# Cross-attention block with feed-forward, then top-2 routed gated expert layer

A Trainium2 kernel in raw Bass, and a series of changes to it. Each change is traced through the code, then its result is given.

The kernel runs 2048 rows of width 256 through cross-attention and a feed-forward part, then sends each row to two of eight gated experts (`T` is 16, `NG` 4, `F` 512, `NS` 39, `NC` 24). During the first part the weight chunks are loaded into four staging places, two in `stage` and two in `xt_area`, and split into high and low parts by the Scalar, Pool and Vector engines. Routing builds one-hot tables, `ohlo` in `xt_area` and `ohs`, `whose` and `weight` in `work`; matmuls into `psR` and `psW` turn them into row indices and weights per slot. An expert pipeline then gathers 128 rows per slot, multiplies with split operands, and scatters with an add, reusing `work` and `xt_area` for `S`, `A`, `Y` and `ATb`. All ordering between engines is by explicit semaphores.

## The inputs

The reference program's inputs, by name, type and shape:

~~~text
x: float32 [2, 1024, 256]
ctx_1024: float32 [2, 64, 256]
L0_xattn_W1: float32 [256, 256]
L0_xattn_b1: float32 [256]
L0_xattn_W2: float32 [256, 256]
L0_xattn_b2: float32 [256]
L0_xattn_gamma: float32 [256]
L0_xattn_beta: float32 [256]
L0_ffn_Wr: float32 [8, 256]
L0_ffn_W1: float32 [8, 1024, 256]
L0_ffn_W2: float32 [8, 256, 512]
~~~

## The kernel

This version passes the check below. Parts that the changes do not touch are left out, as marked.

~~~python
import concourse.bass as bass
from concourse import mybir
from contextlib import ExitStack
def xattn_then_sparse_experts(nc, x, xT, ctx_kv, aW1, aW2, vec_cols, b2, gamma, beta, WrT, eW1, eW2, flat_dram, out):
    f32, f32r, bf16, i32 = mybir.dt.float32, mybir.dt.float32r, mybir.dt.bfloat16, mybir.dt.int32
    ACT = mybir.ActivationFunctionType
    ALU = mybir.AluOpType
    AX = mybir.AxisListType
    P = 128
    N, D = x.shape
    B, U, _ = ctx_kv.shape
    E, _, F2 = eW1.shape
    F = F2 // 2
    KD = D // P
    KF = F // P
    T = N // P
    G = 4
    NG = T // G
    TH = T // B
    TOPK = 2
    Q32 = TOPK * T
    NS = TOPK * T + E - 1
    SCALE = 1.0 / 16.0
    EPS_IN, EPS_LN = 1e-5, 1e-6
# ... lines 25 to 32 left out
    with ctx:
        def sb(name, shape, dt=f32):
            return ctx.enter_context(nc.sbuf_tensor(name, shape, dt))
        def sem(name):
            return ctx.enter_context(nc.semaphore(name))
# ... lines 38 to 98 left out
        eid = sb("eid", [1, NS], i32)
        slotw = sb("slotw", [P, NS])
        gi = sb("gi", [P, NS], i32)
        si = sb("si", [P, NS], i32)
        both = sb("both", [P, T * E], bf16)
        NX = 4
        free = [0]
        zn_flat = zn[:, :, :].rearrange("p t c -> p (t c)")
        def scratch(*dims):
            size = 1
            for d in dims:
                size *= d
            ap = zn_flat[:, free[0]:free[0] + size]
            free[0] += size
            names = "abc"[:len(dims)]
            if len(dims) == 1:
                return ap
            return ap.rearrange(f"p ({' '.join(names)}) -> p {' '.join(names)}", **dict(zip(names, dims)))
# ... lines 117 to 126 left out
        free[0] = NX * D
        ntf, ends, starts = scratch(E), scratch(E), scratch(E)
        tp, nti = scratch(E).bitcast(i32), scratch(E).bitcast(i32)
        posi, hii, loi = (scratch(Q32).bitcast(i32) for _ in range(3))
        pos, lof = scratch(Q32), scratch(Q32)
        ROUND_DOWN = 2 ** 15 - P
        hib = scratch(Q32 // 2).bitcast(bf16)
        wrest = scratch(2, Q32)
        wpart = scratch(3, Q32 // 2).bitcast(bf16)
        old_prob = prob[:, :, :].rearrange("p t u -> p (t u)")
        sval, sk, stok, padg, pads, w01 = (old_prob[:, a * NS:(a + 1) * NS] for a in range(6))
        iota_sq = scratch(NS * Q32 // 2).bitcast(bf16).rearrange("p (s q) -> p s q", s=NS)
        ge = probT[0:1, 0:NS * E].rearrange("p (s e) -> p s e", e=E)
        eidf = probT[0:1, NS * E:NS * E + NS]
        assert free[0] <= 2 * G * D and NS * (E + 1) <= G * P
        ohlo = xt_area[:, :].bitcast(bf16).rearrange("p (q n) -> p q n", q=Q32)
        work_b = work[:, 0:6 * NS * Q32 // 2].bitcast(bf16).rearrange("p (a s q) -> p a s q", a=6, s=NS)
        ohs, whose, weight = work_b[:, 0], work_b[:, 1:3], work_b[:, 3:6]
        at = [NS * Q32 // 2, 0]
        def area(i, n):
            at[i] += n
            return (work, xt_area)[i][:, at[i] - n:at[i]]
        X = zn_flat[:, 0:NX * D].rearrange("p (b c) -> p b c", b=NX)
        S = area(0, 2 * F).rearrange("p (b f) -> p b f", b=2)
        A = area(0, 2 * F).rearrange("p (b f) -> p b f", b=2)
        XTb = work[:, 3 * NS * Q32:3 * NS * Q32 + D].bitcast(bf16).rearrange("p (b k n) -> p b k n", b=2, k=KD)
        Y = area(1, 2 * D).rearrange("p (b c) -> p b c", b=2)
        ATb = area(1, F // 2).bitcast(bf16).rearrange("p (k n) -> p k n", k=KF)
        chunks, frees = [], []
        def w1_chunks(e, free_at):
            for k in range(KD):
                chunks.append((w1_v[:, e, k, :], W1h[:, e, k, :], W1l[:, e, k, :]))
                frees.append(free_at)
        def w2_chunk(e, free_at):
            chunks.append((w2_v[:, e, :, :], W2h[:, e, :, :].rearrange("p k c -> p (k c)"),
                           W2l[:, e, :, :].rearrange("p k c -> p (k c)")))
            frees.append(free_at)
        for e in range(E // 2):
            w1_chunks(e, None)
        for g in range(NG):
            w1_chunks(E // 2 + g, ("qu", g))
            if g > 0:
                w2_chunk(2 * g - 2, ("xs", g - 1))
                w2_chunk(2 * g - 1, ("xs", g - 1))
        w2_chunk(E - 2, ("xs", NG - 1))
        w2_chunk(E - 1, ("xs", NG - 1))
        NC = len(chunks)
        DVE_CHUNKS = (10, 12, 13, 14, 16)
        spare = xt_area[:, :].rearrange("p (b f) -> p b f", b=2)
        MORE = 7
        place = [c % 2 if c < MORE else (2, 3, 1, 0)[(c - MORE) % 4] for c in range(NC)]
        LOAD = (((2,), ()), ((3, 4), ()), ((5,), (6, 7, 8)), ((9,), (10,)), ((11, 12, 13, 14, 15), (16,)))
        ROUND = (((), ()), ((1, 2), (3,)), ((4,), (5,)), ((6,), (7,)), ((8, 9), (10, 11, 12, 13, 14)), ((15,), ()))
        SPLIT = (((), (1, 2)), ((), (3,)), ((4,), (5,)), ((6,), (7, 8, 9)), ((11,), (15,)))
        def rest(table):
            return range(max(c for two in table for one in two for c in one) + 1, NC)
        def staged(c):
            return stage[:, place[c], :] if place[c] < 2 else spare[:, place[c] - 2, :]
        def uses(c):
            return place[:c + 1].count(place[c])
        def before(c):
            return max((d for d in range(c) if place[d] == place[c]), default=None)
        def split_count(c):
            return sum((d in DVE_CHUNKS) == (c in DVE_CHUNKS) for d in range(c + 1))
        with nc.sbuf_tensor("stage", [P, 2, F2], f32) as stage:
            pass
        XTh, XTl = (sb(name, [P, 2, KD, P], f32r) for name in ("XT_high", "XT_low"))
        ATh, ATl = (sb(name, [P, KF, P], f32r) for name in ("AT_high", "AT_low"))
        bank = [ctx.enter_context(nc.psum_tensor(f"bank{i}", [P, 512], f32)) for i in range(8)]
        psH = [bank[0], bank[1]]
        psS, psPT = bank[2], bank[3]
# ... lines 198 to 200 left out
        psX, psA = bank[6], bank[7]
        psC, psR, psW = bank[2], bank[3], bank[5]
        kv_in, aw_in, vec_in, wr_in = sem("kv_in"), sem("aw_in"), sem("vec_in"), sem("wr_in")
        x_in = [sem(f"x_in{g}") for g in range(NG)]
# ... lines 205 to 240 left out
        def bc(ap, shape):
            return ap.broadcast_to(shape)
        def wait_split(eng, c):
            eng.wait_ge(low_dve if c in DVE_CHUNKS else low_pool, split_count(c))
        def wait_place(eng, c):
            if frees[c] is not None:
                what, g = frees[c]
                eng.wait_ge(x1_ok, G * g + G)
                if what == "xs":
                    eng.wait_ge(x1_out[g], 16)
                    eng.wait_ge(flat_ok, G * g + G)
        def split_low(eng, c):
            eng.wait_ge(high_ok, c + 1)
            wait_place(eng, c)
            low = chunks[c][2]
            eng.tensor_tensor(low, staged(c), chunks[c][1].bitcast(f32), ALU.subtract).then_inc(
                low_dve if c in DVE_CHUNKS else low_pool, 1)
        @block.sync
        def _(sp):
            sp.dma_start(kv[:], ctx_kv.rearrange("b u c -> u b c")).then_inc(kv_in, 16)
            def load_x(g):
                ts = slice(g * G, (g + 1) * G)
                sp.dma_start(xs[:, ts, :], x_v[:, ts, :]).then_inc(x_in[g], 16)
            def load_xT(g):
                if g >= 2:
                    sp.wait_ge(score_mm, g - 1)
                sp.dma_start(xTs[:, g % 2, :, :], xT_v[:, :, g * G * P:(g + 1) * G * P]).then_inc(xT_in[g], 16)
            def load_chunk(c):
                if before(c) is not None:
                    wait_split(sp, before(c))
                elif place[c] >= 2:
                    sp.wait_ge(score_mm, NG)
                src = chunks[c][0]
                dst = staged(c)
                if len(src.shape) == 3:
                    dst = dst.rearrange("p (k c) -> p k c", k=KF)
                sp.dma_start(dst, src).then_inc(stage_in[place[c]], 16)
            def store_x1(g):
                ts = slice(G * g, G * g + G)
                sp.wait_ge(x1_ok, G * g + G)
                sp.dma_start(out_v[:, ts, :], xs[:, ts, :]).then_inc(x1_out[g], 16)
            def store_flat(g):
                ts, rs = slice(G * g, G * g + G), slice(G * (g % 2), G * (g % 2) + G)
                sp.wait_ge(flat_ok, G * g + G)
                sp.dma_start(flat_v[:, ts, :], nf[:, rs, :]).then_inc(flat_out[g], 16)
# ... lines 286 to 327 left out
        def _(pool):
# ... lines 329 to 341 left out
            def norm(n, g):
                ts = slice(G * g, G * g + G)
                pool.wait_ge(mv_ok[n], G * g + G)
                nc.gpsimd.tensor_tensor(ve[:, n, ts, :], mv[:, n, :, :], epsr[:, 1 if n in (1, 2) else 0, :, :],
                                        ALU.add).then_inc(ve_ok[n], 1)
                pool.wait_ge(ve_ok[n], g + 1)
                nc.gpsimd.tensor_tensor(rstd[:, n, ts], ve[:, n, ts, 1], mhalf[:], ALU.pow).then_inc(rstd_ok[n], 1)
# ... lines 349 to 356 left out
            def gamma_n(g):
                for j in range(G):
                    r = G * (g % 2) + j
                    pool.wait_ge(n_ok, G * g + j + 1)
                    nc.gpsimd.tensor_tensor(zn[:, r, :], nf[:, r, :], gammaB[:], ALU.mult).then_inc(ng_ok, 1)
            def x_beta(g):
                pool.wait_ge(q_ok, G * g + G)
                for t in range(G * g, G * g + G):
                    nc.gpsimd.tensor_tensor(xs[:, t, :], xs[:, t, :], betaB[:], ALU.add).then_inc(xb_ok, 1)
            norm(0, 0)
            nc.gpsimd.memset(ones3[:], 1.0).then_inc(ones3_ok, 1)
# ... lines 368 to 418 left out
            for a in range(3):
                nc.gpsimd.tensor_tensor(wpart[:, a, :], w, zero[:, 0:Q32], ALU.add).then_inc(wpart_ok, 1)
                pool.wait_ge(wpart_ok, 2 * a + 1)
                if a < 2:
# ... lines 423 to 426 left out
            for a in range(2):
                nc.gpsimd.tensor_tensor(weight[:, a], ohs, bc(wpart[:, a, None, :], (P, NS, Q32)),
                                        ALU.mult).then_inc(weight_pool, 1)
            pool.wait_ge(gi_ok, 1)
            for g in range(NG):
# ... lines 432 to 434 left out
            def gather(s):
                if s >= NX:
                    pool.wait_ge(X_tr, s - NX + 1)
                nc.gpsimd.indirect_dma_start(X[:, s % NX, :], None, flat_dram[:, :],
                                             bass.IndirectOffsetOnAxis(gi[:, s:s + 1], 0)).then_inc(gathered[s % NX], 16)
# ... lines 440 to 442 left out
            for s in range(NS):
# ... lines 444 to 448 left out
                nc.gpsimd.indirect_dma_start(out[:, :], bass.IndirectOffsetOnAxis(si[:, s:s + 1], 0), Y[:, s % 2, :], None,
                                             compute_op=ALU.add).then_inc(scattered, 16)
            pool.wait_ge(scattered, 16 * NS)
        @block.scalar
        def _(act):
            def normalise(n, src, s0, dst, d0, g, done):
                act.wait_ge(nmr_ok[n], g + 1)
                for j in range(G):
                    t = G * g + j
                    nc.scalar.activation(dst[:, d0 + j, :], src[:, s0 + j, :], ACT.Identity,
                                         scale=rstd[:, n, t:t + 1], bias=nmr[:, n, t:t + 1]).then_inc(done, 1)
            def queries(g):
                act.wait_ge(x_in[g], 16)
                normalise(0, xs, G * g, qu, G * g, g, q_ok)
            def exponentials(g):
                act.wait_ge(nb_ok, g + 1)
                if g > 0:
                    act.wait_ge(pT_tr, g)
                b = g // (NG // B)
                for j in range(G):
                    t = G * g + j
                    nc.scalar.activation(prob[:, j, :], psS[:, j * B * U + b * U:j * B * U + (b + 1) * U], ACT.Exp,
                                         scale=r16[:, t:t + 1], bias=nb[:, t:t + 1],
                                         accum_out=zsum[:, t:t + 1]).then_inc(exp_ok, 1)
            def take_prob_t(g):
                act.wait_ge(pT_tr, g + 1)
                if g > 0:
                    act.wait_ge(pv_mm, 2 * g)
                nc.scalar.copy(probT[:], psPT[0:U, :]).then_inc(pT_ok, 1)
            def attention_rows(g):
                if g == 0:
                    act.wait_ge(bb3_in, 48)
                if g >= 2:
                    act.wait_ge(flat_out[g - 2], 16)
                    act.wait_ge(fT_tr, g - 1)
                normalise(1, zn, G * (g % 2), nf, G * (g % 2), g, n_ok)
            def take_n_t(g):
                act.wait_ge(nT_tr, g + 1)
                if g >= 1:
                    act.wait_ge(h_mm, KD * g)
                if g >= 2:
                    act.wait_ge(lg_mm, g - 1)
                for k in range(KD):
                    nc.scalar.copy(nT[:, k, :], psT[k][:]).then_inc(nT_ok, 1)
            def relu(g):
                if g == 0:
                    act.wait_ge(b1_ok, 1)
                else:
                    act.wait_ge(f_mm, 2 * g)
                for k in range(KD):
                    act.wait_ge(h_mm, KD * g + k + 1)
                    nc.scalar.activation(hT[:, k, :], psH[k][:], ACT.Relu, bias=b1f[:, k:k + 1]).then_inc(h_ok, 1)
            def expert_rows(g):
                act.wait_ge(nT_tr, g + 1)
                act.wait_ge(ng_ok, G * g + G)
                normalise(3, xs, G * g, nf, G * (g % 2), g, flat_ok)
            def take_f_t(g):
                act.wait_ge(fT_tr, g + 1)
                if g + 1 < NG:
                    act.wait_ge(h_mm, KD * (g + 2))
                else:
                    act.wait_ge(lg_mm, NG - 1)
                for k in range(KD):
                    nc.scalar.copy(nT[:, k, :], psT[k][:]).then_inc(fT_ok, 1)
            def split_high(c):
                act.wait_ge(stage_in[place[c]], 16 * uses(c))
                nc.scalar.copy(chunks[c][1], staged(c)).then_inc(high_ok, 1)
            act.wait_ge(kT_tr, 1)
# ... lines 517 to 520 left out
            for i in range(NG + 2):
# ... lines 522 to 527 left out
                if i <= NG:
                    for c in ROUND[i][0]:
                        split_high(c)
                if i + 1 < NG:
                    queries(i + 1)
                if i >= 2:
                    expert_rows(i - 2)
                    if i > NG:
                        for c in ROUND[i][0]:
                            split_high(c)
                    take_f_t(i - 2)
                if i < NG:
                    attention_rows(i)
                if i + 1 < NG:
                    exponentials(i + 1)
                for c in ROUND[i][1]:
                    split_high(c)
            for c in rest(ROUND):
                if c == NC - 2:
                    act.wait_ge(dm_ok, 1)
                    nc.scalar.activation(ex[:], dm[:], ACT.Exp).then_inc(ex_ok, 1)
                split_high(c)
            act.wait_ge(low_dve, len(DVE_CHUNKS))
            act.wait_ge(low_pool, NC - len(DVE_CHUNKS))
            def take_xt(s, b, early=False):
                act.wait_ge(X_tr, s + 1)
                if not early:
                    act.wait_ge(val_mm, s - 1)
                ps = psX[:, 0:D].rearrange("p (k n) -> p k n", k=KD)
                nc.scalar.copy(XTh[:, b, :, :], ps).then_inc(XTh_ok, 1)
                nc.scalar.copy(XTb[:, b, :, :], ps).then_inc(XTb_ok, 1)
            def silu(s, b, early=False):
                act.wait_ge(gate_mm, s + 1)
                if not early:
                    act.wait_ge(A_ok, s - 1)
                nc.scalar.activation(S[:, b, :], psG[b][:], ACT.Silu).then_inc(silu_ok, 1)
            def take_at(s, first=False):
                act.wait_ge(A_tr, s + 1)
                if not first:
                    act.wait_ge(y_mm, s)
                ps = psA[:].rearrange("p (k n) -> p k n", k=KF)
                nc.scalar.copy(ATh[:], ps).then_inc(ATh_ok, 1)
                nc.scalar.copy(ATb[:], ps).then_inc(ATb_ok, 1)
            def weigh(s, b, early=False):
                act.wait_ge(y_mm, s + 1)
                if not early:
                    act.wait_ge(scattered, 16 * (s - 1))
                nc.scalar.activation(Y[:, b, :], psY[b][:, 0:D], ACT.Copy, scale=slotw[:, bass.ds(s, 1)]).then_inc(Y_ok, 1)
            take_xt(0, 0, True)
            silu(0, 0, True)
# ... lines 578 to 580 left out
            take_xt(2, 0)
            act.wait_ge(slotw_ok, 1)
            weigh(0, 0, True)
            silu(2, 0)
# ... lines 585 to 604 left out
        def _(dve):
# ... lines 606 to 614 left out
            def norm_stats(n, g, src, s0):
                if g > 0:
                    dve.wait_ge(mv_ok[n], G * g)
                for j in range(G):
                    nc.vector.bn_stats(st[:, n, j, :], src[:, s0 + j, :]).then_inc(stats_d[n], 1)
                dve.wait_ge(stats_d[n], G * g + G)
                if g > 0:
                    dve.wait_ge(ve_ok[n], g)
                for j in range(G):
                    nc.vector.bn_aggr(mv[:, n, j, :], st[:, n, j, :]).then_inc(mv_ok[n], 1)
            def maxima(g):
                ts, b = slice(G * g, G * g + G), g // (NG // B)
                dve.wait_ge(score_mm, g + 1)
                sc = psS[:, :].rearrange("p (t u) -> p t u", t=G)[:, :, b * U:(b + 1) * U]
                nc.vector.reduce_max(mx[:, ts], sc, AX.X).then_inc(mx_ok, 1)
                dve.wait_ge(mx_ok, g + 1)
                dve.wait_ge(r16_ok, g + 1)
                nc.vector.scalar_tensor_tensor(out=nb[:, ts], in0=mx[:, ts], scalar=-1.0, in1=r16[:, ts],
                                               op0=ALU.mult, op1=ALU.mult).then_inc(nb_ok, 1)
            def attended(g):
# ... lines 635 to 641 left out
                for j in range(G):
# ... lines 643 to 645 left out
                    nc.vector.scalar_tensor_tensor(out=zn[:, r, :], in0=psO[j // 2][:, (j % 2) * D:(j % 2 + 1) * D],
                                                   scalar=rz[:, t:t + 1], in1=qu[:, t, :],
                                                   op0=ALU.mult, op1=ALU.add).then_inc(z_ok, 1)
                dve.wait_ge(z_ok, G * g + G)
                norm_stats(1, g, zn, G * (g % 2))
            def ffn_sum(g):
                for j in range(G):
                    t, r = G * g + j, G * (g % 2) + j
                    dve.wait_ge(ng_ok, t + 1)
                    if j % 2 == 0:
                        dve.wait_ge(f_mm, 2 * g + j // 2 + 1)
                    nc.vector.tensor_tensor(qu[:, t, :], psO[j // 2][:, (j % 2) * D:(j % 2 + 1) * D], zn[:, r, :],
                                            ALU.add).then_inc(u_ok, 1)
                dve.wait_ge(u_ok, G * g + G)
                norm_stats(2, g, qu, G * g)
            def after_attention(g):
                dve.wait_ge(rstd_ok[2], g + 1)
                for t in range(G * g, G * g + G):
                    nc.vector.scalar_tensor_tensor(out=qu[:, t, :], in0=qu[:, t, :], scalar=ve[:, 2, t, 0:1],
                                                   in1=gammaB[:], op0=ALU.subtract, op1=ALU.mult).then_inc(v_ok, 1)
                dve.wait_ge(v_ok, G * g + G)
                dve.wait_ge(xb_ok, G * g + G)
                for t in range(G * g, G * g + G):
                    nc.vector.scalar_tensor_tensor(out=xs[:, t, :], in0=qu[:, t, :], scalar=rstd[:, 2, t:t + 1],
                                                   in1=xs[:, t, :], op0=ALU.mult, op1=ALU.add).then_inc(x1_ok, 1)
                dve.wait_ge(x1_ok, G * g + G)
                norm_stats(3, g, xs, G * g)
            def take_logits(g):
                dve.wait_ge(lg_mm, g + 1)
                nc.vector.tensor_copy(lg[:, G * g:G * g + G, :],
                                      psH[1][:, :].rearrange("p (t n) -> p t n", t=G)[:, :, 0:E]).then_inc(lg_ok, 1)
            def x_stats(g):
                dve.wait_ge(x_in[g], 16)
                norm_stats(0, g, xs, G * g)
            x_stats(0)
            dve.wait_ge(vec_in, 48)
            nc.vector.tensor_tensor(bb[:, 0, :], rows[0:1, 0, :], rows[0:1, 1, :], ALU.add).then_inc(bb_d, 1)
            for a in range(3):
                dve.wait_ge(bb_d, 2 * a + 1)
# ... lines 685 to 693 left out
            dve.wait_ge(b1_mm, 1)
            nc.vector.tensor_tensor(b1f[:], psH[0][:, 0:KD], cols[:, 2, :], ALU.add).then_inc(b1_ok, 1)
            for i in range(NG + 3):
                if i >= 3:
# ... lines 698 to 713 left out
            n = [0]
            def link(ins):
                n[0] += 1
                ins.then_inc(step, 1)
                dve.wait_ge(step, n[0])
            v = nc.vector
            TE = (P, T, E)
# ... lines 721 to 724 left out
            for c in range(TOPK):
# ... lines 726 to 728 left out
                link(v.tensor_tensor(pick[:], pick[:], prioB, ALU.mult))
                link(v.reduce_max(pmax[:, c, :], pick[:], AX.X))
                link(v.tensor_tensor(oh[:, c, :, :], bc(pmax[:, c, :, None], TE), prioB, ALU.is_equal))
                if c == 0:
                    link(v.scalar_tensor_tensor(out=lg2[:], in0=oh[:, 0, :, :], scalar=-3e38, in1=lg[:],
                                                op0=ALU.mult, op1=ALU.add))
            v.tensor_tensor(dm[:], m12[:, 1, :], m12[:, 0, :], ALU.subtract).then_inc(dm_ok, 1)
            v.tensor_tensor(both[:].rearrange("p (t e) -> p t e", t=T), oh[:, 0, :, :], oh[:, 1, :, :], ALU.add).then_inc(both_ok, 1)
            dve.wait_ge(count_mm, 1)
            dve.wait_ge(ex_ok, 1)
            v.tensor_scalar(den[:], ex[:], 1.0, None, ALU.add).then_inc(step, 1)
            n[0] += 1
            link(v.tensor_copy(totE[:], psC[:, T * E:2 * T * E].rearrange("p (t e) -> p e t", t=T)))
            v.reciprocal(wts[:, 0, :], den[:]).then_inc(step, 1)
            n[0] += 1
            link(v.tensor_tensor_scan(incl[:].rearrange("p e t -> p (e t)"), first0[:].rearrange("p e t -> p (e t)"),
                                      totE[:].rearrange("p e t -> p (e t)"), 0.0, ALU.mult, ALU.add))
            v.tensor_tensor(wts[:, 1, :], ex[:], wts[:, 0, :], ALU.mult).then_inc(wts_ok, 1)
            v.tensor_scalar(tp[:], incl[:, :, T - 1], float(P - 1), None, ALU.add).then_inc(step, 1)
            n[0] += 1
            link(v.tensor_tensor(excl[:], incl[:], totE[:], ALU.subtract))
            link(v.tensor_scalar(nti[:], tp[:], ROUND_DOWN, None, ALU.bitwise_and))
            link(v.tensor_copy(ntf[:], nti[:]))
            link(v.tensor_tensor_scan(ends[:], ones8[:], ntf[:], 0.0, ALU.mult, ALU.add))
            link(v.tensor_tensor(starts[:], ends[:], ntf[:], ALU.subtract))
            link(v.tensor_tensor(base[:], bc(starts[:, None, :], TE), excl[:].rearrange("p e t -> p t e"), ALU.add))
            link(v.tensor_tensor(rank[:], psC[:, 0:T * E].rearrange("p (t e) -> p t e", t=T), base[:], ALU.add))
            link(v.tensor_tensor(rsel[:], oh[:], bc(rank[:, None, :, :], (P, TOPK, T, E)), ALU.mult))
            link(v.reduce_sum(pos[:].rearrange("p (c t) -> p c t", c=TOPK), rsel[:], AX.X))
            link(v.tensor_copy(posi[:], pos[:]))
            v.tensor_scalar(hii[:], posi[:], ROUND_DOWN, None, ALU.bitwise_and).then_inc(step, 1)
            n[0] += 1
            link(v.tensor_scalar(loi[:], posi[:], P - 1, None, ALU.bitwise_and))
            v.tensor_copy(hib[:], hii[:]).then_inc(step, 1)
            n[0] += 1
            link(v.tensor_copy(lof[:], loi[:]))
            dve.wait_ge(flat_out[NG - 2], 16)
            dve.wait_ge(flat_out[NG - 1], 16)
            dve.wait_ge(fT_tr, NG)
            dve.wait_ge(lg_mm, NG)
            dve.wait_ge(iota_sq_ok, 1)
            SQ = (P, NS, Q32)
            v.tensor_tensor(ohs, iota_sq, bc(hib[:, None, :], SQ), ALU.is_equal).then_inc(ohs_ok, 1)
            dve.wait_ge(ohs_ok, 1)
            v.tensor_tensor(whose[:, 0], ohs, bc(qp1[:, None, :], SQ), ALU.mult).then_inc(whose_ok, 1)
            v.tensor_scalar(whose[:, 1], ohs, pcol[:, 2:3], None, ALU.mult).then_inc(whose_ok, 1)
            for half in (1, 0):
                for c in range(NC):
                    if place[c] == 2 + half and c not in DVE_CHUNKS:
                        wait_split(dve, c)
                for q in range(half * Q32 // 2, (half + 1) * Q32 // 2):
                    v.tensor_scalar(ohlo[:, q, :], iota_p[:], lof[:, q:q + 1], None, ALU.is_equal).then_inc(ohlo_ok, 1)
            dve.wait_ge(slot_mm, 1)
            which, row = psR[:, 0:NS], psR[:, NS:2 * NS]
            v.tensor_scalar(sk[:], which, T + 0.5, -float(N), ALU.is_gt, ALU.mult).then_inc(step, 1)
            v.tensor_scalar(padg[:], which, 0.5, pcol[:, 0:1], ALU.is_lt, ALU.mult).then_inc(step, 1)
            v.tensor_scalar(pads[:], which, 0.5, pcol[:, 1:2], ALU.is_lt, ALU.mult).then_inc(step, 1)
            n[0] += 3
            link(v.tensor_scalar(sval[:], which, float(P), None, ALU.mult))
            link(v.tensor_tensor(sk[:], sk[:], sval[:], ALU.add))
            link(v.tensor_tensor(stok[:], sk[:], row, ALU.add))
            v.scalar_tensor_tensor(out=gi[:], in0=padg[:], scalar=-float(P), in1=stok[:], op0=ALU.add, op1=ALU.add).then_inc(gi_ok, 1)
            v.scalar_tensor_tensor(out=si[:], in0=pads[:], scalar=-float(P), in1=stok[:], op0=ALU.add, op1=ALU.add).then_inc(route_ok, 1)
            link(v.tensor_tensor(ge[:], bc(iota_s[0:1, :, None], (1, NS, E)), bc(ends[0:1, None, :], (1, NS, E)), ALU.is_ge))
            link(v.reduce_sum(eidf[:], ge[:], AX.X))
            v.tensor_scalar(eid[:], eidf[:], float(E - 1), None, ALU.min).then_inc(eid_ok, 1)
            dve.wait_ge(wpart_ok, 5)
            v.tensor_tensor(weight[:, 2], ohs, bc(wpart[:, 2, None, :], SQ), ALU.mult).then_inc(weight_dve, 1)
            def product(s, b, early=False):
                dve.wait_ge(val_mm, s + 1)
                dve.wait_ge(silu_ok, s + 1)
                if not early:
                    dve.wait_ge(A_tr, s - 1)
                v.tensor_tensor(A[:, b, :], psV[b][:], S[:, b, :], ALU.mult).then_inc(A_ok, 1)
            def low_xt(s, b, early=False):
                dve.wait_ge(XTh_ok, s + 1)
                dve.wait_ge(XTb_ok, s + 1)
                if not early:
                    dve.wait_ge(val_mm, s - 1)
                v.tensor_tensor(XTl[:, b, :, :], psX[:, 0:D].rearrange("p (k n) -> p k n", k=KD),
                                XTh[:, b, :, :].bitcast(f32), ALU.subtract).then_inc(XTl_ok, 1)
            def low_at(s, first=False):
                dve.wait_ge(ATh_ok, s + 1)
                dve.wait_ge(ATb_ok, s + 1)
                if not first:
                    dve.wait_ge(y_mm, s)
                v.tensor_tensor(ATl[:], psA[:].rearrange("p (k n) -> p k n", k=KF), ATh[:].bitcast(f32),
                                ALU.subtract).then_inc(ATl_ok, 1)
            low_xt(0, 0, True)
            low_xt(1, 1, True)
            dve.wait_ge(weight_mm, 1)
            link(v.tensor_copy(w01[:], psW[:, 0:NS]))
            link(v.tensor_tensor(w01[:], w01[:], psW[:, NS:2 * NS], ALU.add))
            v.tensor_tensor(slotw[:], w01[:], psW[:, 2 * NS:3 * NS], ALU.add).then_inc(slotw_ok, 1)
            product(0, 0, True)
            low_at(0, True)
            low_xt(2, 0)
            product(1, 1, True)
            low_at(1)
            low_xt(3, 1)
            product(2, 0)
            with dve.Fori(0, (NS - 5) // 2) as i:
                for b in (1, 0):
                    s = 2 * i + 4 - b
                    low_at(s - 1)
                    low_xt(s + 1, 1 - b)
                    product(s, b)
            low_at(NS - 3)
            low_xt(NS - 1, 0)
            product(NS - 2, 1)
            low_at(NS - 2)
            product(NS - 1, 0)
            low_at(NS - 1)
        @block.tensor
        def _(pe):
            pe.wait_ge(ident_ok, 1)
            pe.wait_ge(k_cent, B)
            for k in range(KD):
                for b in range(B):
                    c = (k * B + b) * U
                    last = nc.tensor.transpose(psT[0][:, c:c + U], kc[:, b, k * P:(k + 1) * P], ident[0:U, 0:U])
            last.then_inc(kT_tr, 1)
            def scores(g):
                pe.wait_ge(xT_in[g], 16)
                if g == 0:
                    pe.wait_ge(kT_ok, 1)
                else:
                    pe.wait_ge(exp_ok, G * g)
                for j in range(G):
                    for k in range(KD):
                        last = nc.tensor.matmul(psS[:, j * B * U:(j + 1) * B * U], xTs[:, g % 2, k, j * P:(j + 1) * P], kT[:, k, :],
                                                start=(k == 0), stop=(k == KD - 1))
                last.then_inc(score_mm, 1)
            def prob_t(g):
                pe.wait_ge(exp_ok, G * g + G)
                if g > 0:
                    pe.wait_ge(pT_ok, g)
                for j in range(G):
                    last = nc.tensor.transpose(psPT[0:U, j * P:(j + 1) * P], prob[:, j, :], ident[:])
                last.then_inc(pT_tr, 1)
            def pv(g):
# ... lines 870 to 880 left out
            def rows_t(g, tr):
                for k in range(KD):
                    for j in range(G):
                        last = nc.tensor.transpose(psT[k][:, j * P:(j + 1) * P], nf[:, G * (g % 2) + j, k * P:(k + 1) * P],
                                                   ident[:])
                last.then_inc(tr, 1)
            def attention_t(g):
                pe.wait_ge(n_ok, G * g + G)
                if g == 1:
                    pe.wait_ge(nT_ok, KD)
                elif g > 1:
                    pe.wait_ge(fT_ok, KD * (g - 1))
                rows_t(g, nT_tr)
# ... lines 894 to 925 left out
            def expert_t(g):
                pe.wait_ge(flat_ok, G * g + G)
                if g + 1 < NG:
                    pe.wait_ge(nT_ok, KD * (g + 2))
                else:
                    pe.wait_ge(fT_ok, KD * (NG - 1))
                rows_t(g, fT_tr)
            def logits(g):
# ... lines 934 to 940 left out
                for j in range(G):
                    for k in range(KD):
                        last = nc.tensor.matmul(psH[1][:, j * P:(j + 1) * P], nT[:, k, j * P:(j + 1) * P], wr[:, k, :],
                                                start=(k == 0), stop=(k == KD - 1))
                last.then_inc(lg_mm, 1)
# ... lines 946 to 948 left out
            for m in range(KD):
                for k in range(KD):
                    last = nc.tensor.matmul(psH[0][:, m:m + 1], aw1[:, k, m * P:(m + 1) * P], cols[:, 1, k:k + 1],
                                            start=(k == 0), stop=(k == KD - 1))
            last.then_inc(b1_mm, 1)
# ... lines 954 to 956 left out
                if i < NG:
                    prob_t(i)
                if 1 <= i <= NG:
                    ffn_up(i - 1)
                if i < NG:
                    pv(i)
                if 1 <= i <= NG:
                    ffn_down(i - 1)
                if i >= 2:
                    expert_t(i - 2)
                if i + 1 < NG:
                    scores(i + 1)
                if i >= 2:
                    logits(i - 2)
            pe.wait_ge(both_ok, 1)
            nc.tensor.matmul(psC[:, 0:T * E], tri[:], both[:], start=True, stop=True)
            nc.tensor.matmul(psC[:, T * E:2 * T * E], onesb[:], both[:], start=True, stop=True).then_inc(count_mm, 1)
            pe.wait_ge(whose_ok, 2)
            for i in range(Q32):
                q = (i + Q32 // 2) % Q32
                pe.wait_ge(ohlo_ok, i + 1)
                last = nc.tensor.matmul(psR[:, 0:2 * NS], ohlo[:, q, :], whose[:, :, :, q].rearrange("p a s -> p (a s)"),
                                        start=(i == 0), stop=(i == Q32 - 1))
            last.then_inc(slot_mm, 1)
            pe.wait_ge(eid_ok, 1)
            pe.wait_ge(high_ok, NC)
            pe.wait_ge(low_dve, len(DVE_CHUNKS))
            pe.wait_ge(low_pool, NC - len(DVE_CHUNKS))
            expert_regs = [pe.alloc_register(f"expert{j}") for j in range(NX)]
            def load_expert(s, j):
                pe.reg_load(expert_regs[j % NX], eid[0:1, bass.ds(s, 1)])
            def expert(j):
                return pe.snap(expert_regs[j % NX], min_val=0, max_val=E - 1)
            def w1_at(w, e, k, h):
                return w[:, bass.ds(e, 1), k, h * F:(h + 1) * F].rearrange("p a f -> p (a f)")
            def w2_at(w, e, k):
                return w[:, bass.ds(e, 1), k, :].rearrange("p a c -> p (a c)")
            def rows_in(s, x, n, first=False):
                pe.wait_ge(gathered[x], 16 * n)
                if not first:
                    pe.wait_ge(XTl_ok, s)
                for k in range(KD):
                    last = nc.tensor.transpose(psX[:, k * P:(k + 1) * P], X[:, x, k * P:(k + 1) * P], ident[:])
                last.then_inc(X_tr, 1)
            def gate(s, b, e, early=False):
                pe.wait_ge(XTh_ok, s + 1)
                if not early:
                    pe.wait_ge(silu_ok, s - 1)
                for k in range(KD):
                    nc.tensor.matmul(psG[b][:], XTh[:, b, k, :], w1_at(W1h, e, k, 1), start=(k == 0), stop=False)
                pe.wait_ge(XTb_ok, s + 1)
                for k in range(KD):
                    nc.tensor.matmul(psG[b][:], XTb[:, b, k, :], w1_at(W1l, e, k, 1), start=False, stop=False)
                pe.wait_ge(XTl_ok, s + 1)
                for k in range(KD):
                    last = nc.tensor.matmul(psG[b][:], XTl[:, b, k, :], w1_at(W1h, e, k, 1), start=False, stop=(k == KD - 1))
                last.then_inc(gate_mm, 1)
            def val(s, b, e, early=False):
                if not early:
                    pe.wait_ge(A_ok, s - 1)
                parts = ((XTh, W1h), (XTb, W1l), (XTl, W1h))
                for i, (xp, wp) in enumerate(parts):
                    for k in range(KD):
                        last = nc.tensor.matmul(psV[b][:], xp[:, b, k, :], w1_at(wp, e, k, 0),
                                                start=(i == 0 and k == 0), stop=(i == 2 and k == KD - 1))
                last.then_inc(val_mm, 1)
            def act_t(s, b, first=False):
                pe.wait_ge(A_ok, s + 1)
                if not first:
                    pe.wait_ge(ATl_ok, s)
                for k in range(KF):
                    last = nc.tensor.transpose(psA[:, k * P:(k + 1) * P], A[:, b, k * P:(k + 1) * P], ident[:])
                last.then_inc(A_tr, 1)
            def down(s, b, e, early=False):
                pe.wait_ge(ATh_ok, s + 1)
                if not early:
                    pe.wait_ge(Y_ok, s - 1)
                for k in range(KF):
                    nc.tensor.matmul(psY[b][:, 0:D], ATh[:, k, :], w2_at(W2h, e, k), start=(k == 0), stop=False)
                pe.wait_ge(ATb_ok, s + 1)
                for k in range(KF):
                    nc.tensor.matmul(psY[b][:, 0:D], ATb[:, k, :], w2_at(W2l, e, k), start=False, stop=False)
                pe.wait_ge(ATl_ok, s + 1)
                for k in range(KF):
                    last = nc.tensor.matmul(psY[b][:, 0:D], ATl[:, k, :], w2_at(W2h, e, k), start=False, stop=(k == KF - 1))
                last.then_inc(y_mm, 1)
            def steady(s, j, n, last=False):
                b, e = j % 2, expert(j)
                if not last:
                    load_expert(s + 1, j + 1)
                down(s - 2, b, expert(j - 2))
                gate(s, b, e)
                act_t(s - 1, 1 - b)
                val(s, b, e)
                if not last:
                    rows_in(s + 1, (j + 1) % NX, n)
            for s in range(3):
                load_expert(s, s)
            rows_in(0, 0, 1, True)
            gate(0, 0, expert(0), True)
            val(0, 0, expert(0), True)
            rows_in(1, 1, 1)
            pe.wait_ge(weight_pool, 2)
            pe.wait_ge(weight_dve, 1)
            for q in range(Q32):
                last = nc.tensor.matmul(psW[:, 0:3 * NS], ohlo[:, q, :], weight[:, :, :, q].rearrange("p a s -> p (a s)"),
                                        start=(q == 0), stop=(q == Q32 - 1))
            last.then_inc(weight_mm, 1)
            gate(1, 1, expert(1), True)
            act_t(0, 0, True)
            val(1, 1, expert(1), True)
            rows_in(2, 2, 1)
            load_expert(3, 3)
            down(0, 0, expert(0), True)
            gate(2, 0, expert(2))
            act_t(1, 1)
            val(2, 0, expert(2))
            rows_in(3, 3, 1)
            pe.wait_ge(slotw_ok, 1)
            rounds = (NS - 3) // NX
            with pe.Fori(0, rounds - 1) as i:
                for j in range(NX):
                    steady(NX * i + 3 + j, 3 + j, i + 2)
            for j in range(NX):
                steady(NX * (rounds - 1) + 3 + j, 3 + j, rounds + 1, j == NX - 1)
            down(NS - 2, 1, expert(NS - 2))
            act_t(NS - 1, 0)
            down(NS - 1, 0, expert(NS - 1))
def kernel(x, ctx_1024, L0_xattn_W1, L0_xattn_b1, L0_xattn_W2, L0_xattn_b2, L0_xattn_gamma, L0_xattn_beta,
# ... lines 1086 to 1092 left out
    N = Bb * R
# ... lines 1094 to 1110 left out
    aps = [nc.dram_tensor(f"in_{k}", v.shape, mybir.dt.from_np(v.dtype), kind="ExternalInput").ap() for k, v in ins.items()]
    flat_dram = nc.dram_tensor("flat_rows", (N, D), mybir.dt.float32, kind="Internal").ap()
    out = nc.dram_tensor("out_rows", (N + 128, D), mybir.dt.float32, kind="ExternalOutput").ap()
# ... lines 1114 to 1117 left out
~~~

## The check

Each version is built for the chip and then run in the instruction-level simulator with its race detector on. The run must end, and the outputs must be finite and agree with the reference within bounds. A version can fail by a data race (a PSUM bank conflict among them), a semaphore race, a deadlock, NaN or inf, wrong values, a read of memory that it has not written, or a refusal by the build. The simulator fills memory that was never written with NaN and refuses most reads of bytes that still belong to an earlier tile.

## Change 1, to the kernel above

~~~diff
--- before.py
+++ after.py
@@ -142,14 +142,14 @@
         ohlo = xt_area[:, :].bitcast(bf16).rearrange("p (q n) -> p q n", q=Q32)
         work_b = work[:, 0:6 * NS * Q32 // 2].bitcast(bf16).rearrange("p (a s q) -> p a s q", a=6, s=NS)
         ohs, whose, weight = work_b[:, 0], work_b[:, 1:3], work_b[:, 3:6]
-        at = [NS * Q32 // 2, 0]
+        at = [0, 0]
         def area(i, n):
             at[i] += n
             return (work, xt_area)[i][:, at[i] - n:at[i]]
         X = zn_flat[:, 0:NX * D].rearrange("p (b c) -> p b c", b=NX)
+        XTb = area(0, D).bitcast(bf16).rearrange("p (b k n) -> p b k n", b=2, k=KD)
         S = area(0, 2 * F).rearrange("p (b f) -> p b f", b=2)
         A = area(0, 2 * F).rearrange("p (b f) -> p b f", b=2)
-        XTb = work[:, 3 * NS * Q32:3 * NS * Q32 + D].bitcast(bf16).rearrange("p (b k n) -> p b k n", b=2, k=KD)
         Y = area(1, 2 * D).rearrange("p (b c) -> p b c", b=2)
         ATb = area(1, F // 2).bitcast(bf16).rearrange("p (k n) -> p k n", k=KF)
         chunks, frees = [], []
@@ -794,6 +794,10 @@
             v.tensor_scalar(eid[:], eidf[:], float(E - 1), None, ALU.min).then_inc(eid_ok, 1)
             dve.wait_ge(wpart_ok, 5)
             v.tensor_tensor(weight[:, 2], ohs, bc(wpart[:, 2, None, :], SQ), ALU.mult).then_inc(weight_dve, 1)
+            dve.wait_ge(weight_mm, 1)
+            link(v.tensor_copy(w01[:], psW[:, 0:NS]))
+            link(v.tensor_tensor(w01[:], w01[:], psW[:, NS:2 * NS], ALU.add))
+            v.tensor_tensor(slotw[:], w01[:], psW[:, 2 * NS:3 * NS], ALU.add).then_inc(slotw_ok, 1)
             def product(s, b, early=False):
                 dve.wait_ge(val_mm, s + 1)
                 dve.wait_ge(silu_ok, s + 1)
@@ -816,10 +820,6 @@
                                 ALU.subtract).then_inc(ATl_ok, 1)
             low_xt(0, 0, True)
             low_xt(1, 1, True)
-            dve.wait_ge(weight_mm, 1)
-            link(v.tensor_copy(w01[:], psW[:, 0:NS]))
-            link(v.tensor_tensor(w01[:], w01[:], psW[:, NS:2 * NS], ALU.add))
-            v.tensor_tensor(slotw[:], w01[:], psW[:, 2 * NS:3 * NS], ALU.add).then_inc(slotw_ok, 1)
             product(0, 0, True)
             low_at(0, True)
             low_xt(2, 0)
~~~

The change lays `XTb`, `S` and `A` out from the start of `work`, and moves the Vector engine's `slotw` computation, with its `weight_mm` wait, ahead of `low_xt(0, 0, True)`. Two things are to be checked: whether `weight_mm` can be reached before any `XTl_ok` increment, and whether `take_xt` writes `XTb` only after every read of `ohs` beneath it.

The Vector engine now stops at `dve.wait_ge(weight_mm, 1)` with `low_xt(0, 0, True)` still behind it, so `XTl_ok` stands at 0. The `psW` matmuls that post `weight_mm` are issued after `gate(0, 0, expert(0), True)`, which itself waits for `XTl_ok` at 1. That is a closed circle, but it shows only when every engine has stopped.

A write breaks earlier. `ohs` fills columns 0 to 623 of `work`, and `XTb` now fills 0 to 255. Pool reads all of `ohs` in the two `weight[:, a]` products, the second raising `weight_pool` to 2. `take_xt(0, 0, True)` waits for `X_tr` at 1, from `rows_in(0, 0, 1, True)`, which waits for `gathered[0]` at 16; `pe.wait_ge(weight_pool, 2)` stands after `rows_in(1, 1, 1)`.

The gather is issued behind the products, yet the Trainium skill's page "GPSIMD Engine Reference" says a Pool instruction's completion gates only what waits on its semaphore. The Scalar copy into `XTb` therefore races with Pool's read of `ohs`, before the Tensor engine parks.

Verdict: it fails with a data race.

Result: the version failed with a data race.

~~~text
RaceCondition: Single-core race (core 0)
WRITE(work) without proper synchronization with prior op READ(work) which is Pool instruction #146, but this WRITE is only synchronized with Pool instructions through #144.
Prior Instruction I-423 :  PL TensorTensor out=[dt.bfloat16@work_set+4992:[[8192, 128], [1, 1248]]] in=[dt.bfloat16@work_set:[[8192, 128], [1, 1248]], dt.bfloat16@zn_set+2640:[[4096, 128], [0, 39], [1, 32]]] op=AluOpType.mult  update:S[weight_pool]++1
Current Instruction I-1004 : ACT TensorCopy out=[dt.bfloat16@work_set:[[8192, 128], [1, 256]]] in=[dt.float32@bank6_set:[[512, 128], [1, 256]]]  update:S[XTb_ok]++1
~~~

## Change 2, to the kernel above

~~~diff
--- before.py
+++ after.py
@@ -147,9 +147,9 @@
             at[i] += n
             return (work, xt_area)[i][:, at[i] - n:at[i]]
         X = zn_flat[:, 0:NX * D].rearrange("p (b c) -> p b c", b=NX)
+        XTb = area(0, D).bitcast(bf16).rearrange("p (b k n) -> p b k n", b=2, k=KD)
         S = area(0, 2 * F).rearrange("p (b f) -> p b f", b=2)
         A = area(0, 2 * F).rearrange("p (b f) -> p b f", b=2)
-        XTb = work[:, 3 * NS * Q32:3 * NS * Q32 + D].bitcast(bf16).rearrange("p (b k n) -> p b k n", b=2, k=KD)
         Y = area(1, 2 * D).rearrange("p (b c) -> p b c", b=2)
         ATb = area(1, F // 2).bitcast(bf16).rearrange("p (k n) -> p k n", k=KF)
         chunks, frees = [], []
~~~

The change takes `XTb` from the running `work` area ahead of `S` and `A`, which shifts both up by `D` columns, where it previously lay past `weight`. Two things are to be checked: whether `take_xt(0, 0, True)` writes `XTb` only after the `psR` matmuls have read `whose`, and whether `silu` writes the part of `S` over `weight` only after the `psW` matmuls.

`at[0]` starts at `NS * Q32 // 2`, 624. `XTb` now takes columns 624 to 879, `S` 880 to 1903 and `A` 1904 to 2927; `ohs` ends at 623, `whose` spans 624 to 1871 and `weight` 1872 to 3743. The `psR` matmuls end with `slot_mm`, which the Vector engine awaits before posting `gi_ok`. Pool waits on `gi_ok` before the gathers, `rows_in(0, 0, 1, True)` on `gathered[0]`, and `take_xt(0, 0, True)` on `X_tr`. Every read of `whose` is over when `XTb` is written.

`S[:, 0, :]` ends at 1391, inside `whose`. `S[:, 1, :]` runs from 1392 to 1903 and covers the first 32 columns of `weight`. `silu` with `s` at 1 waits for `gate_mm` at 2, posted by `gate(1, 1, expert(1), True)`, issued after the `psW` matmuls. The Trainium skill's page "TensorE: Matmul & The Clock Gate" states that matmuls complete in program order, so `weight` has been read.

`A` lies wholly over `weight`, and `product(0, 0, True)` follows `dve.wait_ge(weight_mm, 1)`.

Verdict: it passes the check.

Result: the version passed the check.

## Change 3, to the kernel above

~~~diff
--- before.py
+++ after.py
@@ -543,7 +543,7 @@
                 for c in ROUND[i][1]:
                     split_high(c)
             for c in rest(ROUND):
-                if c == NC - 2:
+                if c == NC - 4:
                     act.wait_ge(dm_ok, 1)
                     nc.scalar.activation(ex[:], dm[:], ACT.Exp).then_inc(ex_ok, 1)
                 split_high(c)
~~~

The change moves the Scalar engine's wait on `dm_ok` and its `Exp` into `ex` from before chunk `NC - 2` to before chunk `NC - 4` of the remaining `split_high` calls. Two things are to be checked: whether the Vector engine can reach `dm` without `split_high` of chunk `NC - 4` or later, and whether `NC - 4` lies within `rest(ROUND)`.

`DVE_CHUNKS` ends at 16, so a `split_low` of a Vector chunk waits for `high_ok` at 17 or less. The last logits are matmuls on `nT`, which `take_f_t(3)` fills in round 5, ahead of the loop over `rest(ROUND)`. On reaching chunk 20 the Scalar engine has brought `high_ok` to 20 and `fT_ok` to 8.

While it waits for `dm_ok`, `split_low` of chunk 20 needs `high_ok` at 21, which leaves `low_pool` at 15. The loads of chunks 22 and 23 wait for the splits of 18 and 19, counts 14 and 15, so they are not held. The Vector engine asks for counts 16 and 19 in the `ohlo` loop, behind the subtraction into `dm`. `dm` is thus reached with chunk 20 unsplit.

`chunks` receives 8, then 2, then three times 4, then 2 entries, so `NC` is 24 and `NC - 4` is 20. The largest entry of `ROUND` is 15, so `rest(ROUND)` runs from 16 to 23 and contains 20. The `Exp` is issued once, and `dve.wait_ge(ex_ok, 1)`, which stands after `dm_ok` is posted, is met.

Verdict: it passes the check.

Result: the version passed the check.

## Change 4, on top of change 2

~~~diff
--- before.py
+++ after.py
@@ -142,7 +142,7 @@
         ohlo = xt_area[:, :].bitcast(bf16).rearrange("p (q n) -> p q n", q=Q32)
         work_b = work[:, 0:6 * NS * Q32 // 2].bitcast(bf16).rearrange("p (a s q) -> p a s q", a=6, s=NS)
         ohs, whose, weight = work_b[:, 0], work_b[:, 1:3], work_b[:, 3:6]
-        at = [NS * Q32 // 2, 0]
+        at = [0, 0]
         def area(i, n):
             at[i] += n
             return (work, xt_area)[i][:, at[i] - n:at[i]]
@@ -176,7 +176,7 @@
         MORE = 7
         place = [c % 2 if c < MORE else (2, 3, 1, 0)[(c - MORE) % 4] for c in range(NC)]
         LOAD = (((2,), ()), ((3, 4), ()), ((5,), (6, 7, 8)), ((9,), (10,)), ((11, 12, 13, 14, 15), (16,)))
-        ROUND = (((), ()), ((1, 2), (3,)), ((4,), (5,)), ((6,), (7,)), ((8, 9), (10, 11, 12, 13, 14)), ((15,), ()))
+        ROUND = (((), ()), ((1, 2), (3,)), ((4,), (5,)), ((6,), (7,)), ((8, 9), (10, 11, 12, 13, 14, 15)), ((16, 17), ()))
         SPLIT = (((), (1, 2)), ((), (3,)), ((4,), (5,)), ((6,), (7, 8, 9)), ((11,), (15,)))
         def rest(table):
             return range(max(c for two in table for one in two for c in one) + 1, NC)
@@ -543,7 +543,7 @@
                 for c in ROUND[i][1]:
                     split_high(c)
             for c in rest(ROUND):
-                if c == NC - 2:
+                if c == NC - 4:
                     act.wait_ge(dm_ok, 1)
                     nc.scalar.activation(ex[:], dm[:], ACT.Exp).then_inc(ex_ok, 1)
                 split_high(c)
@@ -772,12 +772,11 @@
             dve.wait_ge(ohs_ok, 1)
             v.tensor_tensor(whose[:, 0], ohs, bc(qp1[:, None, :], SQ), ALU.mult).then_inc(whose_ok, 1)
             v.tensor_scalar(whose[:, 1], ohs, pcol[:, 2:3], None, ALU.mult).then_inc(whose_ok, 1)
-            for half in (1, 0):
-                for c in range(NC):
-                    if place[c] == 2 + half and c not in DVE_CHUNKS:
-                        wait_split(dve, c)
-                for q in range(half * Q32 // 2, (half + 1) * Q32 // 2):
-                    v.tensor_scalar(ohlo[:, q, :], iota_p[:], lof[:, q:q + 1], None, ALU.is_equal).then_inc(ohlo_ok, 1)
+            for c in range(NC):
+                if place[c] >= 2 and c not in DVE_CHUNKS:
+                    wait_split(dve, c)
+            for q in range(Q32):
+                v.tensor_scalar(ohlo[:, q, :], iota_p[:], lof[:, q:q + 1], None, ALU.is_equal).then_inc(ohlo_ok, 1)
             dve.wait_ge(slot_mm, 1)
             which, row = psR[:, 0:NS], psR[:, NS:2 * NS]
             v.tensor_scalar(sk[:], which, T + 0.5, -float(N), ALU.is_gt, ALU.mult).then_inc(step, 1)
@@ -794,6 +793,10 @@
             v.tensor_scalar(eid[:], eidf[:], float(E - 1), None, ALU.min).then_inc(eid_ok, 1)
             dve.wait_ge(wpart_ok, 5)
             v.tensor_tensor(weight[:, 2], ohs, bc(wpart[:, 2, None, :], SQ), ALU.mult).then_inc(weight_dve, 1)
+            dve.wait_ge(weight_mm, 1)
+            link(v.tensor_copy(w01[:], psW[:, 0:NS]))
+            link(v.tensor_tensor(w01[:], w01[:], psW[:, NS:2 * NS], ALU.add))
+            v.tensor_tensor(slotw[:], w01[:], psW[:, 2 * NS:3 * NS], ALU.add).then_inc(slotw_ok, 1)
             def product(s, b, early=False):
                 dve.wait_ge(val_mm, s + 1)
                 dve.wait_ge(silu_ok, s + 1)
@@ -816,10 +819,6 @@
                                 ALU.subtract).then_inc(ATl_ok, 1)
             low_xt(0, 0, True)
             low_xt(1, 1, True)
-            dve.wait_ge(weight_mm, 1)
-            link(v.tensor_copy(w01[:], psW[:, 0:NS]))
-            link(v.tensor_tensor(w01[:], w01[:], psW[:, NS:2 * NS], ALU.add))
-            v.tensor_tensor(slotw[:], w01[:], psW[:, 2 * NS:3 * NS], ALU.add).then_inc(slotw_ok, 1)
             product(0, 0, True)
             low_at(0, True)
             low_xt(2, 0)
@@ -978,6 +977,12 @@
                 last = nc.tensor.matmul(psR[:, 0:2 * NS], ohlo[:, q, :], whose[:, :, :, q].rearrange("p a s -> p (a s)"),
                                         start=(i == 0), stop=(i == Q32 - 1))
             last.then_inc(slot_mm, 1)
+            pe.wait_ge(weight_pool, 2)
+            pe.wait_ge(weight_dve, 1)
+            for q in range(Q32):
+                last = nc.tensor.matmul(psW[:, 0:3 * NS], ohlo[:, q, :], weight[:, :, :, q].rearrange("p a s -> p (a s)"),
+                                        start=(q == 0), stop=(q == Q32 - 1))
+            last.then_inc(weight_mm, 1)
             pe.wait_ge(eid_ok, 1)
             pe.wait_ge(high_ok, NC)
             pe.wait_ge(low_dve, len(DVE_CHUNKS))
@@ -1056,12 +1061,6 @@
             gate(0, 0, expert(0), True)
             val(0, 0, expert(0), True)
             rows_in(1, 1, 1)
-            pe.wait_ge(weight_pool, 2)
-            pe.wait_ge(weight_dve, 1)
-            for q in range(Q32):
-                last = nc.tensor.matmul(psW[:, 0:3 * NS], ohlo[:, q, :], weight[:, :, :, q].rearrange("p a s -> p (a s)"),
-                                        start=(q == 0), stop=(q == Q32 - 1))
-            last.then_inc(weight_mm, 1)
             gate(1, 1, expert(1), True)
             act_t(0, 0, True)
             val(1, 1, expert(1), True)
~~~

The change starts `S`, `A` and `XTb` at the front of `work`, advances some `split_high` calls and the `Exp`, writes `ohlo` in ascending `q`, and moves the `psW` matmuls and `slotw` earlier. Two things are to be checked: whether each `psR` matmul's `ohlo_ok` count covers the `ohlo[:, q, :]` it reads, and whether `take_xt` writes `XTb` only after all reads of `ohs`.

The Vector loop now writes `ohlo[:, q, :]` for `q` from 0 to 31 with one `ohlo_ok` increment each, so a count of 1 stands for `q` 0. The Tensor loop still has `q = (i + Q32 // 2) % Q32`: at `i` 0 it waits for 1 and reads `ohlo[:, 16, :]`, whose write is sixteen Vector instructions away. Counts 1 to 16 cover `q` 0 to 15, while those matmuls read 16 to 31.

`ohlo[:, 16, :]` is the first 64 fp32 columns of `spare[:, 1, :]`, place 3 in `xt_area`. The Vector engine waited for the split of chunk 20, the last one there, so these bytes are fp32 weights. Read as bf16, the lower half of each word is mantissa bits taken for sign, exponent and fraction; 254 of the 65536 patterns are NaN, and 8192 such halves are read. The first `psR` matmul takes in NaN.

The second place holds: `pe.wait_ge(weight_pool, 2)` and `pe.wait_ge(weight_dve, 1)` now precede `rows_in(0, 0, 1, True)`, so `X_tr` reaches 1, and `XTb` is written, after the reads of `ohs`.

Verdict: it produces NaN or inf.

Result: the version produced NaN or inf.

~~~text
NonfiniteError: xt_area has 37 nan elements, 0.225830078125%
~~~

## Change 5, to the kernel above

~~~diff
--- before.py
+++ after.py
@@ -142,7 +142,7 @@
         ohlo = xt_area[:, :].bitcast(bf16).rearrange("p (q n) -> p q n", q=Q32)
         work_b = work[:, 0:6 * NS * Q32 // 2].bitcast(bf16).rearrange("p (a s q) -> p a s q", a=6, s=NS)
         ohs, whose, weight = work_b[:, 0], work_b[:, 1:3], work_b[:, 3:6]
-        at = [NS * Q32 // 2, 0]
+        at = [0, 0]
         def area(i, n):
             at[i] += n
             return (work, xt_area)[i][:, at[i] - n:at[i]]
@@ -794,6 +794,10 @@
             v.tensor_scalar(eid[:], eidf[:], float(E - 1), None, ALU.min).then_inc(eid_ok, 1)
             dve.wait_ge(wpart_ok, 5)
             v.tensor_tensor(weight[:, 2], ohs, bc(wpart[:, 2, None, :], SQ), ALU.mult).then_inc(weight_dve, 1)
+            dve.wait_ge(weight_mm, 1)
+            link(v.tensor_copy(w01[:], psW[:, 0:NS]))
+            link(v.tensor_tensor(w01[:], w01[:], psW[:, NS:2 * NS], ALU.add))
+            v.tensor_tensor(slotw[:], w01[:], psW[:, 2 * NS:3 * NS], ALU.add).then_inc(slotw_ok, 1)
             def product(s, b, early=False):
                 dve.wait_ge(val_mm, s + 1)
                 dve.wait_ge(silu_ok, s + 1)
@@ -816,10 +820,6 @@
                                 ALU.subtract).then_inc(ATl_ok, 1)
             low_xt(0, 0, True)
             low_xt(1, 1, True)
-            dve.wait_ge(weight_mm, 1)
-            link(v.tensor_copy(w01[:], psW[:, 0:NS]))
-            link(v.tensor_tensor(w01[:], w01[:], psW[:, NS:2 * NS], ALU.add))
-            v.tensor_tensor(slotw[:], w01[:], psW[:, 2 * NS:3 * NS], ALU.add).then_inc(slotw_ok, 1)
             product(0, 0, True)
             low_at(0, True)
             low_xt(2, 0)
~~~

The change starts `S` and `A` at column 0 of `work`, and moves the Vector engine's `weight_mm` wait and `slotw` computation ahead of `low_xt(0, 0, True)`. Two things are to be checked: whether `silu(0, 0, True)` writes `S` only after every read of `ohs`, and whether the Tensor engine can signal `weight_mm` before the Vector engine has signalled `XTl_ok`.

`S` now covers columns 0 to 1023 of `work`, over `ohs` at 0 to 623. `silu(0, 0, True)` waits for `gate_mm` at 1, posted at the end of `gate(0, 0, expert(0), True)`, while `pe.wait_ge(weight_pool, 2)` comes later, after `rows_in(1, 1, 1)`. The Tensor engine's own order therefore does not put Pool's products that read `ohs` before that write. But `gate_mm` also needs `XTl_ok` at 1, which the Vector engine now posts after its wait for `weight_mm`, so the order would hold if `gate_mm` could rise.

`dve.wait_ge(weight_mm, 1)` now stands ahead of `low_xt(0, 0, True)`, so `XTl_ok` stays at 0. The Tensor engine, in `gate(0, 0, expert(0), True)`, issues the `XTh` and `XTb` matmuls and then meets `pe.wait_ge(XTl_ok, s + 1)`, a wait for 1. Behind that wait stand `val`, `rows_in(1, 1, 1)` and the `psW` block that posts `weight_mm`.

The Vector engine waits for `weight_mm` from the Tensor engine, which waits for `XTl_ok` from the Vector engine. With `gate_mm` at 0 the Scalar engine stays in `silu(0, 0, True)`, so `S` is never written: the deadlock comes before the overlap can matter.

Verdict: it deadlocks.

Result: the version deadlocked.

~~~text
DeadlockException: Deadlock detected!
simulate(): machine quiescent with 18 timeline(s) still parked — deadlock:
  core 0 I-1006: parked on SemWait { wait: SyncWait { sync_type: semaphore, id: 226, ant_name: Some("gate_mm"), wait_mode: sem_ge_imm, wait_value: Some(1), wait_reg: None }, receive_overhead_ns: 8 }
  core 0 I-1008: parked on DeviceAcquire { device: Engine { engine: Activation, component: WAIT_STAGE }, role: OTHER, parts: DeviceParts { mask: 65535, mode: 0 } }
  core 0 I-1009: parked on DeviceAcquire { device: Engine { engine: Activation, component: WAIT_STAGE }, role: OTHER, parts: DeviceParts { mask: 65535, mode: 0 } }
  core 0 I-1011: parked on DeviceAcquire { device: Engine { engine: Activation, component: WAIT_STAGE }, role: OTHER, parts: DeviceParts { mask: 65535, mode: 0 } }
[cut]
~~~
